# A change to a kernel

A Trainium2 kernel in raw Bass for eight cores. Each change is traced through the code before it is run; then its result is given, and at the end why.

## The inputs

The reference program's inputs, by name, type and shape, before any split over the cores:

~~~text
L0_attn_hidden_states: float32 [2, 1024, 256]
L0_attn_Wq: float32 [256, 256]
L0_attn_Wk: float32 [256, 64]
L0_attn_Wv: float32 [256, 64]
L0_attn_Wo: float32 [256, 256]
L0_ffn_w1: float32 [704, 256]
L0_ffn_w2: float32 [704, 256]
L0_ffn_w3: float32 [256, 704]
L1_attn_wq: float32 [2048, 256]
L1_attn_wk: float32 [512, 256]
L1_attn_wv: float32 [512, 256]
L1_attn_wo: float32 [256, 2048]
L1_ffn_w1: float32 [1024, 256]
L1_ffn_b1: float32 [1024]
L1_ffn_w2: float32 [256, 1024]
L1_ffn_b2: float32 [256]
~~~

## The kernel

This version passes the check below. Parts that the changes do not touch are left out, as marked.

~~~python
from contextlib import ExitStack
import numpy as np
import concourse.bass as bass
from concourse import mybir
F32 = mybir.dt.float32
F16 = mybir.dt.float16
U32 = mybir.dt.uint32
ALU = mybir.AluOpType
ACT = mybir.ActivationFunctionType
AX = mybir.AxisListType
CORES = 8
P = 128
B, S, DM = 2, 1024, 256
CPR = CORES // B
OWN = S // CPR
WIN = 32
SO = WIN + OWN
ROWS = (P, P, WIN)
COL0 = (WIN, WIN + P, 0)
NT = len(ROWS)
ORDER = (0, 2, 1)
NOWN = OWN // P
GROUPS = ((0, WIN + P), (WIN + P, SO))
GTILES = ((0, 2), (1,))
NG = len(GROUPS)
GN = GROUPS[0][1]
NK = S // P
KC = DM // P
EPS = 1e-5
BANK = 512
H0, KV0, D0 = 16, 4, 16
G0 = H0 // KV0
HD0 = H0 + KV0
QKV0 = (H0 + 2 * KV0) * D0
QD = 32
GQC = [G0 * (b - a) for a, b in GROUPS]
KV_ORDER = (0, 2, 1, 3)
PAIRS = H0 // 2
MT = [(g, j, i) for g in range(NG) for j in KV_ORDER for i in range(GQC[g] // P)]
NH = GQC[0] // P
GJ = [(g, j) for g in range(NG) for j in KV_ORDER]
NST = len(GJ) * NK
QTILES = -(-SO // P)
TW = 4 * D0
TMAX = 2 * D0
F0 = 704
FC0 = [P] * (F0 // P) + [F0 % P]
NF0 = len(FC0)
H1, KV1, D1 = 32, 8, 64
G1 = H1 // KV1
QB = 32
NQB = P // QB
LQ = NQB * G1 * QB
NM = NQB * G1
GP1 = KV1 // 2
NU = NOWN * GP1
NR = KV1 * D1
F1 = 1024
NF1 = F1 // P
U_PIECES = 8
MASKED = -60000.0
PROJ = [(0, None), (2, None)] + [(0, u) for u in range(GP1)] + [(1, None)] + [(1, GP1 + u) for u in range(GP1)]
NPJ = len(PROJ)
def build(nc, x_in, cos0, sin0, cos1, sin1, ident, pick, mask, wqkv0, wo0, w1, w2, w3,
          wq1, wk1, wv1, wo1, f1w1, f1b1, f1w2, f1b2, out):
    ctx = ExitStack()
    with ctx:
        def sb(name, shape, dt=F32):
            return ctx.enter_context(nc.sbuf_tensor(name, shape, dt))
        def sem(name):
            return ctx.enter_context(nc.semaphore(name))
        psum = ctx.enter_context(nc.psum_tensor("psum", [P, 8, BANK], F32))
        def bank(i):
            return psum[:, i, :]
        def bank16(i):
            return psum[:, i, :].bitcast(F16)
        def shared(name, words):
            area = sb(name, [P, words])
            def part():
                at = [0]
                def cut(cols, dt=F32):
                    n = cols if dt == F32 else cols // 2
                    a = area[:, at[0]:at[0] + n]
                    at[0] += n
                    assert at[0] <= words, (name, at[0], words)
                    return a if dt == F32 else a.bitcast(dt)
                return cut
            return part
        id32 = sb("id32", [P, P])
        id16 = sb("id16", [P, P], F16)
        pick_s = sb("pick_s", [P, P])
        mask16 = sb("mask16", [P, 2, LQ], F16)
        c0 = sb("c0", [P, NK, 8])
        s0 = sb("s0", [P, NK, 8])
        c1 = sb("c1", [P, NT, 32])
        s1 = sb("s1", [P, NT, 2, 32])
        wqkv0_s = sb("wqkv0_s", [P, KC, QKV0])
# ... lines 98 to 113 left out
        NLN = NK + 2 * NT + NOWN
# ... lines 115 to 125 left out
        KT1 = sb("KT1", [P, GP1, SO])
        area0 = shared("area0", 3 * NK * DM)
        cut = area0()
        xk = cut(NK * DM).rearrange("p (t d) -> p t d", t=NK)
        xkn = cut(NK * DM).rearrange("p (t d) -> p t d", t=NK)
        xkT = cut(KC * S).rearrange("p (k s) -> p k s", k=KC)
        cut = area0()
        Vb = cut(NOWN * NQB * GP1 * P).rearrange("p (b g d) -> p b g d", b=NOWN * NQB, g=GP1)
        NFR = 4
        gate = cut(NFR * GN).rearrange("p (r n) -> p r n", r=NFR)
        hhi = cut(8 * SO, F16).rearrange("p (f n) -> p f n", f=8)
        area1 = shared("area1", 7936)
        cut = area1()
        QTf = cut(PAIRS * SO, F16)
        QT = [QTf[:, PAIRS * a:PAIRS * b].rearrange("p (i s) -> p i s", i=PAIRS) for a, b in GROUPS]
        KT = cut(KV0 // 2 * S, F16).rearrange("p (i s) -> p i s", i=KV0 // 2)
        V0 = cut(NK * KV0 * QD).rearrange("p (t g d) -> p t g d", t=NK, g=KV0)
        PR = 4
        prob0 = cut(PR * G0 * GN).rearrange("p (r n) -> p r n", r=PR)
        cut = area1()
        sT = cut(2 * LQ).rearrange("p (r n) -> p r n", r=2)
        sE = cut(2 * LQ).rearrange("p (r n) -> p r n", r=2)
        PT = cut(2 * LQ).rearrange("p (r n) -> p r n", r=2)
# ... lines 149 to 152 left out
        sboth = cut(2 * NM).rearrange("p (r n) -> p r n", r=2)
        osum = sb("osum", [P, GN])
        area3 = shared("area3", 3200)
        cut = area3()
        QR = 3
        qk32 = cut(QR * HD0 * D0).rearrange("p (r h d) -> p r h d", r=QR, h=HD0)
        ropeA = cut(HD0 * 8).rearrange("p (h d) -> p h d", h=HD0)
        ropeB = cut(HD0 * 8).rearrange("p (h d) -> p h d", h=HD0)
        T16 = cut(QR * HD0 * TW, F16).rearrange("p (r h d) -> p r h d", r=QR, h=HD0)
        cut = area3()
        hid = cut(NFR * GN).rearrange("p (r n) -> p r n", r=NFR)
        hlo = cut(8 * SO, F16).rearrange("p (f n) -> p f n", f=8)
        on = sb("on", [P, KV0, SO])
        mneg = sb("mneg", [P, len(MT) + 2 * NH], F16)
        warm = sb("warm", [P, BANK], F16)
        vals = sb("vals", [P, NT, NR])
        less16 = sb("less16", [P, 2 * KC * F1 // U_PIECES], F16)
        area2 = shared("area2", 2 * KC * F0 + NF0 * DM + 2 * KC * F1)
        cut = area2()
        raw1 = cut(KC * F0)
        raw2 = cut(KC * F0)
        raw3 = cut(NF0 * DM)
        raw4 = cut(KC * F1)
        raw5 = cut(NF1 * DM)
        cut = area2()
        rA = cut(2 * NR).rearrange("p (r n) -> p r n", r=2)
        rB = cut(2 * NR).rearrange("p (r n) -> p r n", r=2)
        rot = cut(2 * NR).rearrange("p (r n) -> p r n", r=2)
        QT1 = cut(2 * G1 * P).rearrange("p (r c s) -> p r c s", r=2, c=G1)
        xk_loaded = [sem(f"xk_loaded{i}") for i in range(4)]
        ident_loaded = sem("ident_loaded")
        loaded = sem("loaded")
        rawt_loaded = sem("rawt_loaded")
        rawu_loaded = sem("rawu_loaded")
        x_loaded = sem("x_loaded")
        wo0_zeroed = sem("wo0_zeroed")
        wo0_loaded = sem("wo0_loaded")
        l1_loaded = sem("l1_loaded")
        wo1_loaded = sem("wo1_loaded")
        x_stored = sem("x_stored")
        id16_done = sem("id16_done")
        wzero = sem("wzero")
        absdone = sem("absdone")
        ones_done = sem("ones_done")
        sum_ready = sem("sum_ready")
        thr_done = sem("thr_done")
        qstep = sem("qstep")
        less_done = sem("less_done")
        u_done = sem("u_done")
        warm_zeroed = sem("warm_zeroed")
        pad_filled = sem("pad_filled")
        prep = sem("prep")
        vb_zeroed = sem("vb_zeroed")
        stat_done = sem("stat_done")
        var_ready = sem("var_ready")
        eps_added = sem("eps_added")
        rstd_ready = sem("rstd_ready")
        xn_ready = sem("xn_ready")
        xn_moved = sem("xn_moved")
        xT_ready = sem("xT_ready")
        qkv_ready = sem("qkv_ready")
        v0_out = sem("v0_out")
        rope_mul = sem("rope_mul")
        rope_done = sem("rope_done")
        hi_done = sem("hi_done")
        lo_done = sem("lo_done")
        qa_ready = sem("qa_ready")
        qb_ready = sem("qb_ready")
        kT_ready = sem("kT_ready")
        qa_moved = sem("qa_moved")
        qb_moved = sem("qb_moved")
        kT_moved = sem("kT_moved")
        half_ready = sem("half_ready")
        half_done = sem("half_done")
        comb_done = sem("comb_done")
        max_ready = sem("max_ready")
        max_done = sem("max_done")
        mrow_ready = sem("mrow_ready")
        mrow_moved = sem("mrow_moved")
        st_ready = sem("st_ready")
        exp_done = sem("exp_done")
        pv_done = sem("pv_done")
        osum_done = sem("osum_done")
        den_ready = sem("den_ready")
        orec_done = sem("orec_done")
        o_done = sem("o_done")
        wo_ready = sem("wo_ready")
        xa_res = sem("xa_res")
        hi2_done = sem("hi2_done")
        lo2_done = sem("lo2_done")
        up_ready = sem("up_ready")
        gate_done = sem("gate_done")
        hid_done = sem("hid_done")
        hhi_done = sem("hhi_done")
        hlo_done = sem("hlo_done")
        down_ready = sem("down_ready")
        xb_res = sem("xb_res")
        b2_done = sem("b2_done")
        xd_res = sem("xd_res")
        wh_done = sem("wh_done")
        wl_done = sem("wl_done")
        xh_done = sem("xh_done")
        xo_moved = sem("xo_moved")
        pj_ready = sem("pj_ready")
        pj_read = sem("pj_read")
        pj_rot = sem("pj_rot")
        tr_ready = sem("tr_ready")
        tr_moved = sem("tr_moved")
        vp_ready = sem("vp_ready")
        vp_moved = sem("vp_moved")
        vb_placed = [sem(f"vb_placed{i}") for i in range(NT)]
        sc_ready = sem("sc_ready")
        sT_done = sem("sT_done")
        mx_done = sem("mx_done")
        mb_done = sem("mb_done")
        sub_done = sem("sub_done")
        ex_done = sem("ex_done")
        sm_done = sem("sm_done")
        sb_done = sem("sb_done")
        rc_done = sem("rc_done")
        nrm_done = sem("nrm_done")
        pT_done = sem("pT_done")
        pv1_ready = sem("pv1_ready")
        pv1_moved = sem("pv1_moved")
        op_done = sem("op_done")
        xc_res = sem("xc_res")
        block = ctx.enter_context(nc.Block())
        dve, act, pe, pool = nc.vector, nc.scalar, nc.tensor, nc.gpsimd
        MM = pe.matmul
        LN_ORDER = [(0, t) for t in range(NK)] + [(1, 0), (1, 2), (2, 0), (2, 2), (1, 1), (2, 1), (3, 0), (3, 1)]
        def ln_index(use, t):
            return LN_ORDER.index((use, t))
        def ln_stats(e, use, t):
            i = ln_index(use, t)
            rows = P if use == 0 else ROWS[t]
            src = xk[:, t, :] if use == 0 else x[0:rows, t, :]
            dve.bn_stats(stats[0:rows, i, :], src).then_inc(stat_done, 1)
            e.wait_ge(stat_done, i + 1)
            dve.bn_aggr(mv[0:rows, i, :], stats[0:rows, i, :]).then_inc(var_ready, 1)
        def ln_pow(e, use, t, n=1):
            i = ln_index(use, t)
            rows = P if use == 0 else ROWS[t]
            r = rstd[0:rows, i:i + n]
            e.wait_ge(var_ready, i + n)
            pool.tensor_scalar(r, mv[0:rows, i:i + n, 1], EPS, None, ALU.add).then_inc(eps_added, n)
            e.wait_ge(eps_added, i + n)
            pool.tensor_tensor(r, r, mhalf[0:rows, 0:n], ALU.pow).then_inc(rstd_ready, n)
        def ln_norm(e, use, t):
            i = ln_index(use, t)
            rows = P if use == 0 else ROWS[t]
            e.wait_ge(rstd_ready, i + 1)
            if use >= 2:
                e.wait_ge(xn_moved, ln_index(use - 1, t) + 1)
            src, dst = (xk[:, t, :], xkn[:, t, :]) if use == 0 else (x[0:rows, t, :], xn[0:rows, t, :])
            dve.tensor_scalar(dst, src, mv[0:rows, i, 0:1], rstd[0:rows, i:i + 1], ALU.subtract, ALU.mult).then_inc(xn_ready, 1)
        def ln_turn(e, use, t, dst):
            rows = P if use == 0 else ROWS[t]
            src = xkn[:, t, :] if use == 0 else xn[0:rows, t, :]
            e.wait_ge(xn_ready, ln_index(use, t) + 1)
            for k in range(KC):
                last = pe.transpose(dst[:, k, :], src[:, k * P:(k + 1) * P], id32[0:rows, 0:rows])
            last.then_inc(xn_moved, 1)
        SUM_BANK = 7
        THR_OPS = 4
        SB = KV0 * NK
        EARLY_SLOTS = (
            "half half half half half max max row max max max max row max max max out max max row max max max out "
            "max max row max max max max out row max max max ").split()
        LATE_SLOTS = (
            "row out max max max out max row max max max out max row out out ").split()
        SINGLE = {("row", 0): 6, ("row", 5): 4, ("out", 3): 0, ("out", 4): 4, ("row", 6): 3, ("out", 5): 3, ("row", 7): 0,
                  ("out", 6): 1, ("out", 7): 6}
        slots = []
        pair = 0
        counts = {"half": 0, "max": NH, "row": 0, "out": 0}
        for kind in EARLY_SLOTS + LATE_SLOTS:
            late = len(slots) >= len(EARLY_SLOTS)
            if (kind, counts[kind]) in SINGLE:
                b = SINGLE[kind, counts[kind]]
            else:
                b = 0 if late else pair
                pair = 2 - pair
            slots.append((kind, counts[kind], b))
            counts[kind] += 1
        def max_tiles(r):
            return [m for m in range(len(MT)) if MT[m][0:2] == GJ[r]]
        nth = [[s[0] for s in slots[:n + 1]].count(kind) for n, (kind, _, _) in enumerate(slots)]
        def emptied(n):
            kind = slots[n][0]
            signal = {"half": half_done, "max": max_done, "row": mrow_moved, "out": o_done}[kind]
            return signal, nth[n] + (NH if kind == "half" else 0)
        def last_use(b, before):
            return max(n for n in range(before) if slots[n][2] == b)
        def half_bank(i):
            return 7 if i % 2 else 5
        def query_pieces(u):
            for g, (a, b) in enumerate(GROUPS):
                lo, hi = max(a, u * P), min(b, (u + 1) * P)
                if lo < hi:
                    yield g, lo - a, hi - a, lo - u * P
        def exp_count(step, part=0):
            return 2 * step + part if step < SB else 2 * SB + step - SB
        def half_rows(j):
            return slice(TW * (j // 2), TW * (j // 2) + TW)
        def max_row(j):
            return slice(TW * (j // 2) + TMAX, TW * (j // 2) + TMAX + 1)
        def head_pairs(j, first=0, n=G0):
            return slice(G0 * (j % 2) + first, G0 * (j % 2) + first + n)
        def paired(area, u, h0, h1):
            return area[:, u % QR, h0:h1, :].rearrange("p (i e) (r d) -> p e i r d", e=2, r=4)
        def by_half(area, u, h0, h1):
            return area[:, u % QR, h0:h1, :].rearrange("p (e i) d -> p e i d", e=2)
        def score_bank(step, part=0):
            return 4 + (2 * step + part) % 3 if step < SB else 5 + (step - SB) % 2
        def group_size(step):
            a, b = GROUPS[GJ[step // NK][0]]
            return b - a
        WO_BANK = {0: 2, 2: 3, 1: 4}
        TURN_BANK = (3, 5)
        UP_BANKS = ((4, 2), (6, 7))
        DOWN_BANK = {0: 3, 2: 4, 1: 7}
        def up_index(layer, g, f):
            return NF0 * g + f if layer == 0 else 2 * NF0 + NF1 * g + f
        def columns(layer, g):
            return GROUPS[g] if layer == 0 else (COL0[g], COL0[g] + P)
        def split_high(e, layer, g):
            a, b = columns(layer, g)
            src = bank(TURN_BANK[g] if layer == 0 else 2)[:, 0:KC * (b - a)].rearrange("p (k s) -> p k s", k=KC)
            e.wait_ge(xn_moved, ln_index(1, GTILES[g][-1]) + 1 if layer == 0 else ln_index(3, g) + 1)
            act.copy(xhi[:, :, a:b], src).then_inc(hi2_done, 1)
        def split_low(e, layer, g):
            a, b = columns(layer, g)
            src = bank(TURN_BANK[g] if layer == 0 else 2)[:, 0:KC * (b - a)].rearrange("p (k s) -> p k s", k=KC)
            e.wait_ge(hi2_done, 2 * layer + g + 1)
            dve.tensor_tensor(xlo[:, :, a:b], src, xhi[:, :, a:b], ALU.subtract).then_inc(lo2_done, 1)
# ... lines 388 to 401 left out
        def up1_bank(g, f):
            return UP1_BANKS[(NF1 * g + f) % len(UP1_BANKS)]
        def minus_max(e, engine, u):
            e.wait_ge(mb_done, u + 1)
            if u >= 2:
                e.wait_ge(pT_done, u - 1)
            engine.tensor_tensor(sE[:, u % 2, :].rearrange("p (m c) -> p m c", c=QB),
                                 sT[:, u % 2, :].rearrange("p (m c) -> p m c", c=QB),
                                 mboth[:, u % 2, :].unsqueeze(2).to_broadcast([P, NM, QB]), ALU.subtract).then_inc(sub_done, 1)
        def normalise(e, engine, u):
            e.wait_ge(rc_done, u + 1)
            v = sE[:, u % 2, :].rearrange("p (m c) -> p m c", c=QB)
            engine.tensor_tensor(v, v, sboth[:, u % 2, :].unsqueeze(2).to_broadcast([P, NM, QB]), ALU.mult).then_inc(nrm_done, 1)
        V_ORDER = (0, 2, 1)
        VP = tuple((q, part, ev) for q in range(NQB) for part in range(2) for ev in range(2))
        def value_moves(i):
            t = V_ORDER[i]
            first = NQB * t if t < NOWN else -1
            return [(q, part, ev, first + q + part) for q, part, ev in VP
                    if q < ROWS[t] // QB and 0 <= first + q + part < NOWN * NQB]
        V_MOVES = [16 * len(value_moves(i)) for i in range(NT)]
        RAW_W = [wk1_s[:]] + [wq1_s[:, :, g * NR:(g + 1) * NR] for g in range(GP1)]
        RAW_W.insert(2, wv1_s[:])
        V_PIECE = 2
        def weight_piece(u):
            g = None if u is None else u % GP1
            return 0 if g is None else (1 if g == 0 else g + 2)
        def weight_halves(n):
            if n == 0:
                return halves0[:, :, 0, :], halves0[:, :, 1, :]
            both = RAW_W[n - 1].bitcast(F16)
            return both[:, :, 0:NR], both[:, :, NR:2 * NR]
        def weight_high(e, n):
            if n == 0:
                e.wait_ge(l1_loaded, 16 * 6)
            else:
                e.wait_ge(wl_done, n)
            act.copy(weight_halves(n)[0], RAW_W[n]).then_inc(wh_done, 1)
        def weight_low(e, n):
            e.wait_ge(wh_done, n + 1)
            high, low = weight_halves(n)
            pool.tensor_tensor(low, RAW_W[n], high, ALU.subtract).then_inc(wl_done, 1)
        @block.sync
        def _(e):
            def loads(signal, *pairs):
                for dst, src in pairs:
                    e.dma_start(dst, src).then_inc(signal, 16)
            for i in range(4):
                loads(xk_loaded[i], (xk[:, 2 * i:2 * i + 2, :],
                                     x_in[2 * i * P:2 * (i + 1) * P, :].rearrange("(t p) d -> p t d", p=P)))
            for i in range(4):
                e.wait_ge(xk_loaded[i], 16)
            e.wait_ge(loaded, 16 * 3)
            loads(rawt_loaded,
                  (raw1.rearrange("p (k f) -> p k f", k=KC), w1.rearrange("(k p) f -> p k f", p=P)),
                  (raw2.rearrange("p (k f) -> p k f", k=KC), w2.rearrange("(k p) f -> p k f", p=P)),
                  (raw3.rearrange("p (k f) -> p k f", f=DM)[:, 0:5, :], w3[0:640, :].rearrange("(k p) f -> p k f", p=P)),
                  (raw3[0:64, 5 * DM:], w3[640:704, :]))
            loads(rawu_loaded,
                  (raw4.rearrange("p (k f) -> p k f", k=KC), f1w1.rearrange("(k p) f -> p k f", p=P)),
                  (raw5.rearrange("p (k f) -> p k f", f=DM), f1w2.rearrange("(k p) f -> p k f", p=P)))
            loads(x_loaded, (pick_s[:], pick), (x[:, 0:NOWN, :], x_in[WIN:SO, :].rearrange("(t p) d -> p t d", p=P)),
                  (x[0:WIN, NOWN, :], x_in[0:WIN, :]))
            e.wait_ge(wo0_zeroed, 1)
            for h in range(G0):
                loads(wo0_loaded, (wo0_s[QD * h:QD * h + D0, :, :],
                                   wo0.rearrange("(j h d) f -> h d j f", h=G0, d=D0)[h]))
            loads(l1_loaded,
                  (mask16[:].rearrange("p a n -> p (a n)"), mask),
                  (c1[:].rearrange("p t c -> p (t c)"), cos1),
                  (s1[:].rearrange("p t a c -> p (t a c)"), sin1),
                  (wk1_s[:], wk1.rearrange("(k p) f -> p k f", p=P)),
                  (wq1_s[:], wq1.rearrange("(k p) f -> p k f", p=P)),
                  (wv1_s[:], wv1.rearrange("(k p) f -> p k f", p=P)))
            loads(wo1_loaded,
                  (wo1_s[:], wo1.rearrange("(k p) f -> p k f", p=P)),
                  (b1c[:], f1b1),
                  (b2r[:], f1b2.rearrange("(a n) -> a n", a=1).to_broadcast([P, DM])))
            for i in range(NT):
                e.wait_ge(vp_moved, i + 1)
                if i == 0:
                    e.wait_ge(vb_zeroed, 1)
                for q, part, ev, b in value_moves(i):
                    quad = QB * (2 * part + ev)
                    loads(vb_placed[i], (Vb[quad:quad + QB, b, :, ev * D1:(ev + 1) * D1],
                                         vals[QB * q:QB * q + QB, i, :].rearrange("p (g e d) -> p g e d", e=2, d=D1)[:, :, ev, :]))
            for t in range(NOWN):
                e.wait_ge(xd_res, t + 1)
                e.dma_start(out[t * P:(t + 1) * P, :], x[:, t, :]).then_inc(x_stored, 16)
            e.wait_ge(x_stored, 16 * NOWN)
        @block.tensor
        def _(e):
            def queries(m):
                g, j, i = MT[m]
                return QT[g][half_rows(j), head_pairs(j), :].rearrange("p h s -> p (h s)")[:, i * P:(i + 1) * P]
            def keys(j, first, n):
                return KT[half_rows(j), j % 2, first:first + n]
            def half(m, second, b):
                j = MT[m][1]
                MM(bank(b), queries(m), keys(j, second * BANK, BANK), start=True, stop=True, tile_position=(TW * (j // 2), 0)
                   ).then_inc(half_ready, 1)
            e.wait_ge(warm_zeroed, 1)
            def keep_warm(n, b):
                for _ in range(n):
                    MM(bank(b), warm[:, 0:P], warm[:], start=True, stop=True)
            keep_warm(14, 7)
            e.wait_ge(ident_loaded, 16)
            def turn_keys(t):
                if t >= 2:
                    e.wait_ge(xT_ready, t - 1)
                ln_turn(e, 0, t, bank(t % 2)[:, 0:KC * P].rearrange("p (k s) -> p k s", k=KC))
            def qkv0(u):
                e.wait_ge(xT_ready, u + 1)
                if u >= 2:
                    e.wait_ge(rope_mul, u - 1)
                    e.wait_ge(v0_out, u - 1)
                if u == 0:
                    e.wait_ge(loaded, 16 * 3)
                first = 0 if u < QTILES else H0 * D0
                for k in range(KC):
                    last = MM(bank(2 + u % 2)[:, first:QKV0], xkT[:, k, u * P:(u + 1) * P], wqkv0_s[:, k, first:],
                              start=(k == 0), stop=(k == KC - 1))
                last.then_inc(qkv_ready, 1)
            def turn_qk(u):
                if u == 0:
                    e.wait_ge(id16_done, 1)
                e.wait_ge(lo_done, u + 1)
                groups = ((4, 0, 4, qa_ready, qa_moved), (5, 4, 8, qb_ready, qb_moved), (6, 8, 10, kT_ready, kT_moved))
                for o, i0, i1, ready, moved in groups[0 if u < QTILES else 2:]:
                    rows = min(P, SO - u * P) if o < 6 else P
                    if u >= 1:
                        e.wait_ge(moved, u)
                    for i in range(i0, i1):
                        last = pe.transpose(bank16(o)[:, (i - i0) * P:(i - i0) * P + rows],
                                            T16[0:rows, u % QR, 2 * i:2 * i + 2, :].rearrange("p e c -> p (e c)"), id16[0:rows, 0:rows])
                    last.then_inc(ready, 1)
            def first_half(i):
                if i == 0:
                    e.wait_ge(qa_moved, QTILES)
                    e.wait_ge(qb_moved, QTILES)
                    e.wait_ge(kT_moved, NK // 2)
                if i >= 2:
                    e.wait_ge(half_done, i - 1)
                half(i, 0, half_bank(i))
            def slot_ready(n):
                kind, which, b = slots[n]
                before = [] if kind == "row" and which == 0 else [m for m in range(n) if slots[m][2] == b or (b == 1 and slots[m][0:3:2] == ("max", 0))]
                if before:
                    signal, value = emptied(before[-1])
                    e.wait_ge(signal, value)
                if (kind, which) == ("row", 5):
                    e.wait_ge(exp_done, exp_count(SB))
                if (kind, which) in (("row", 6), ("out", 5)):
                    e.wait_ge(lo2_done, 1)
                if n == 0:
                    e.wait_ge(kT_moved, NK)
                    e.wait_ge(rope_mul, NK)
                    e.wait_ge(v0_out, NK)
            def key_maxima(n, part):
                kind, which, b = slots[n]
                j = MT[which][1]
                return MM(bank(b + part), queries(which), keys(j, part * BANK, BANK), start=True, stop=True, tile_position=(TW * (j // 2), 0))
            def slot(n):
                slot_ready(n)
                kind, which, b = slots[n]
                if kind == "half":
                    half(which, 1, b)
                elif kind == "max":
                    key_maxima(n, 0)
                    key_maxima(n, 1).then_inc(max_ready, 1)
                elif kind == "row":
                    if which == 0:
                        e.wait_ge(comb_done, 1)
                    else:
                        e.wait_ge(max_done, max_tiles(which)[-1] + 1 - NH)
                    at = max_row(GJ[which][1])
                    dst = psum[at, b, :].bitcast(F16)
                    for i, m in enumerate(max_tiles(which)):
                        last = MM(dst[:, i * P:(i + 1) * P], mneg[:, m:m + 1], id16[:],
                                  start=True, stop=True, is_transpose=True, tile_position=(0, at.start))
                    last.then_inc(mrow_ready, 1)
                else:
                    n = group_size(NK * which)
                    if which == 0:
                        e.wait_ge(x_loaded, 16 * 3)
                    e.wait_ge(osum_done, which + 1)
                    MM(bank(b)[:, 0:n], pick_s[:], osum[:, 0:n], start=True, stop=True).then_inc(den_ready, 1)
            def weight_totals():
                e.wait_ge(ones_done, 1)
                e.wait_ge(absdone, 6)
                e.wait_ge(half_done, NH)
                MM(bank(SUM_BANK)[:, 0:6], ones[:], wabs[:, 0:6], start=True, stop=False, skip_group_check=True)
                MM(bank(SUM_BANK)[:, 2:3], ones[:], wabs[:, 3:4], start=False, stop=True, skip_group_check=True).then_inc(sum_ready, 1)
            def scores0(step, part):
                r, kt = divmod(step, NK)
                g, j = GJ[r]
                if kt == 0 and part == 0:
                    e.wait_ge(mrow_moved, r + 1)
                used = [exp_count(n, i) for n in range(max(0, step - 2), step) for i in range(2 if n < SB else 1)
                        if score_bank(n, i) == score_bank(step, part)]
                if used:
                    e.wait_ge(exp_done, used[-1] + 1)
                first, heads = (2 * part, 2) if g == 0 else (0, G0)
                q = QT[g][half_rows(j), head_pairs(j, first, heads), :].rearrange("p h s -> p (h s)")
                MM(bank(score_bank(step, part))[:, 0:heads * group_size(step)], keys(j, kt * P, P), q,
                   start=True, stop=True, tile_position=(TW * (j // 2), 0)).then_inc(st_ready, 1)
            def products(step):
                r, kt = divmod(step, NK)
                n = group_size(step)
                if kt == 0:
                    if r >= 1:
                        e.wait_ge(osum_done, r)
                    else:
                        e.wait_ge(thr_done, THR_OPS)
                e.wait_ge(exp_done, exp_count(step + 1))
                for h in range(G0):
                    last = MM(psum[QD * h:QD * h + QD, 7, 0:n], V0[:, kt, GJ[r][1], :], prob0[:, step % PR, h * n:(h + 1) * n],
                              start=(kt == 0), stop=(kt == NK - 1), tile_position=(0, QD * h))
                last.then_inc(pv_done, 1)
            def out0(t, j):
                last = MM(bank(WO_BANK[t])[0:ROWS[t], 0:DM], on[:, j, COL0[t]:COL0[t] + ROWS[t]], wo0_s[:, j, :],
                          start=(j == 0), stop=(j == KV0 - 1))
                if j == KV0 - 1:
                    last.then_inc(wo_ready, 1)
            def turn0(g):
                a, b = GROUPS[g]
                dst = bank(TURN_BANK[g])[:, 0:KC * (b - a)].rearrange("p (k s) -> p k s", k=KC)
                for t in GTILES[g]:
                    ln_turn(e, 1, t, dst[:, :, COL0[t] - a:COL0[t] - a + ROWS[t]])
            def up0(g, f):
                a, b = GROUPS[g]
                n, size = up_index(0, g, f), FC0[f]
                if f == 0:
                    e.wait_ge(qstep, 3 * 4)
                    e.wait_ge(lo2_done, g + 1)
                    if g == 0:
                        e.wait_ge(o_done, KV0 + 1)
                if f >= 2:
                    e.wait_ge(hid_done, n - 1)
                o = bank(UP_BANKS[g][f % 2])[0:size, 0:2 * GN].rearrange("p (w s) -> p w s", w=2)
                for i, w in enumerate((t1, t2)):
                    for k in range(KC):
                        for part, xs in enumerate((xhi, xlo)):
                            last = MM(o[:, i, 0:b - a], w[:, k, f * P:f * P + size], xs[:, k, a:b],
                                      start=(k == 0 and part == 0), stop=(k == KC - 1 and part == 1))
                last.then_inc(up_ready, 1)
            def down0(t):
                g = 1 if t == 1 else 0
                if t == 0:
                    e.wait_ge(o_done, KV0 + 2)
                else:
                    e.wait_ge(hid_done, NF0 * (g + 1))
                for f, size in enumerate(FC0):
                    e.wait_ge(hlo_done, up_index(0, g, f) + 1)
                    for part, hs in enumerate((hhi, hlo)):
                        last = MM(bank(DOWN_BANK[t])[0:ROWS[t], 0:DM], hs[0:size, f, COL0[t]:COL0[t] + ROWS[t]], t3[0:size, f, :],
                                  start=(f == 0 and part == 0), stop=(f == NF0 - 1 and part == 1))
                last.then_inc(down_ready, 1)
            def turn_x(t):
                if t != ORDER[0]:
                    e.wait_ge(xo_moved, ORDER.index(t))
                if t == 1:
                    e.wait_ge(vp_moved, 2)
                ln_turn(e, 2, t, bank(2)[:, 0:KC * ROWS[t]].rearrange("p (k s) -> p k s", k=KC))
            def halves_product(o, t, piece):
                rows, cols = ROWS[t], slice(COL0[t], COL0[t] + ROWS[t])
                e.wait_ge(wl_done, piece + 1)
                high, low = weight_halves(piece)
                terms = [(xs, k, w) for k in range(KC) for xs, w in ((xqhi, high), (xqhi, low), (xqlo, high))]
                for i, (xs, k, w) in enumerate(terms):
                    last = MM(o[0:rows, :], xs[:, k, cols], w[:, k, :], start=(i == 0), stop=(i == len(terms) - 1))
                return last
            def project(n):
                t, u = PROJ[n]
                e.wait_ge(xo_moved, ORDER.index(t) + 1)
                if n < 2:
                    signal, value = emptied(last_use(n, len(slots)))
                    e.wait_ge(signal, value)
                else:
                    e.wait_ge(pj_read, n - 1)
                halves_product(bank(n % 2), t, weight_piece(u)).then_inc(pj_ready, 1)
            def attend(step, n=None):
                beside = n is not None and slots[n][0] == "max"
                if step < 0:
                    e.wait_ge(prep, 2)
                    scores0(0, 0)
                    scores0(0, 1)
                else:
                    if step + 1 < NST:
                        scores0(step + 1, 0)
                    if beside:
                        slot_ready(n)
                        last = key_maxima(n, 0)
                    if step + 1 < SB:
                        scores0(step + 1, 1)
                    if beside:
                        key_maxima(n, 1).then_inc(max_ready, 1)
                    if step >= 2 and step % 2 == 0:
                        products(step - 2)
                        products(step - 1)
                if n is not None and not (beside and step >= 0):
                    slot(n)
            def out0_early(g):
                if g == 0:
                    e.wait_ge(wo0_loaded, 16 * G0)
                    signal, value = emptied(last_use(2, len(slots)))
                    e.wait_ge(signal, value)
                else:
                    e.wait_ge(xb_res, 2)
                e.wait_ge(o_done, KV0 * (g + 1) - 1)
                for j in range(KV0 - 1):
                    for t in GTILES[g]:
                        out0(t, j)
            def out0_last(g):
                e.wait_ge(o_done, KV0 * (g + 1))
                for t in GTILES[g]:
                    out0(t, KV0 - 1)
            def turn_heads(n):
                rows = ROWS[PROJ[n][0]]
                if n >= 1:
                    e.wait_ge(tr_moved, n)
                e.wait_ge(pj_rot, n + 1)
                for c in range(4):
                    last = pe.transpose(bank(3)[:, c * P:c * P + rows], rot[0:rows, n % 2, c * P:(c + 1) * P], id32[0:rows, 0:rows])
                last.then_inc(tr_ready, 1)
            def values(i):
                t = V_ORDER[i]
                if i >= 1:
                    e.wait_ge(vp_moved, i)
                else:
                    e.wait_ge(xo_moved, 2)
                if t == 1:
                    e.wait_ge(xo_moved, NT)
                halves_product(bank(2), t, V_PIECE).then_inc(vp_ready, 1)
            def scores(u):
                s, gp = u // GP1, u % GP1
                n = [m for m in range(NPJ) if PROJ[m][1] == u][0]
                e.wait_ge(tr_moved, n + 1)
                if u >= 2:
                    e.wait_ge(sT_done, u - 1)
                elif u == 0:
                    e.wait_ge(xa_res, NT)
                else:
                    e.wait_ge(lo2_done, 2)
                o = 4 + u % 2
                MM(bank(o)[:, 0:LQ], id16[:], mask16[:, 1 if s == 0 else 0, :], start=True, stop=False, skip_group_check=True)
                for q in range(NQB):
                    for part in range(2):
                        k0 = (NQB * s + q + 1 - part) * QB
                        for ev in range(2):
                            quad = 32 * (2 * part + ev)
                            rows = slice(ev * D1, (ev + 1) * D1)
                            last = MM(psum[quad:quad + 32, o, q * P:(q + 1) * P], KT1[rows, gp, k0:k0 + QB],
                                      QT1[rows, u % 2, :, q * QB:(q + 1) * QB],
                                      start=False, stop=True, tile_position=(ev * D1, quad), skip_group_check=True)
                last.then_inc(sc_ready, 1)
            def outputs(u):
# ... lines 759 to 768 left out
                for q in range(NQB):
                    o = bank(6).rearrange("p (h s) -> p h s", h=G1)[:, :, q * QB:(q + 1) * QB]
                    last = MM(o, Vb[:, NQB * s + q, gp, :],
                              PT[:, u % 2, q * P:(q + 1) * P].rearrange("p (h s) -> p h s", h=G1), start=True, stop=True)
                last.then_inc(pv1_ready, 1)
            def out1(u):
# ... lines 775 to 781 left out
                for h in range(G1):
                    last = MM(bank(7)[:, s * DM:(s + 1) * DM], OT1[:, u % 2, h, :], wo1_s[:, G1 * gp + h, :],
                              start=(gp == 0 and h == 0), stop=(gp == GP1 - 1 and h == G1 - 1))
                last.then_inc(op_done, 1)
            def turn1(t):
                if t:
                    e.wait_ge(lo2_done, 2 + t)
                ln_turn(e, 3, t, bank(2)[:, 0:KC * P].rearrange("p (k s) -> p k s", k=KC))
            def up1(t, f):
# ... lines 791 to 794 left out
                if n == 0:
                    e.wait_ge(u_done, U_PIECES)
                    e.wait_ge(pj_read, NPJ)
                    e.wait_ge(tr_moved, NPJ)
                if n >= len(UP1_BANKS):
                    e.wait_ge(gate_done, 2 * NF0 + n - len(UP1_BANKS) + 1)
                for k in range(KC):
                    for part, xs in enumerate((xhi, xlo)):
                        last = MM(bank(up1_bank(t, f))[:, 0:P], u1[:, k, f * P:(f + 1) * P], xs[:, k, a:b],
                                  start=(k == 0 and part == 0), stop=(k == KC - 1 and part == 1))
                last.then_inc(up_ready, 1)
            def down1(t):
                a, b = columns(1, t)
                e.wait_ge(sT_done, NU)
                for f in range(NF1):
                    e.wait_ge(hlo_done, up_index(1, t, f) + 1)
                    for part, hs in enumerate((hhi, hlo)):
                        last = MM(bank(4 + t)[:, 0:DM], hs[:, f, a:b], u2[:, f, :],
                                  start=(f == 0 and part == 0), stop=(f == NF1 - 1 and part == 1))
                last.then_inc(down_ready, 1)
            for n in range(3):
# ... lines 816 to 987 left out
        def _(e):
# ... lines 989 to 1002 left out
            def move_keys(t):
                e.wait_ge(xn_moved, t + 1)
                act.copy(xkT[:, :, t * P:(t + 1) * P],
                         bank(t % 2)[:, 0:KC * P].rearrange("p (k s) -> p k s", k=KC)).then_inc(xT_ready, 1)
# ... lines 1007 to 1030 left out
            def move_qb(u):
                e.wait_ge(qb_ready, u + 1)
                for g, a, b, r in query_pieces(u):
                    last = act.copy(QT[g][:, G0:2 * G0, a:b],
                                    bank16(5)[:, 0:G0 * P].rearrange("p (i s) -> p i s", i=G0)[:, :, r:r + b - a])
                last.then_inc(qb_moved, 1)
            def row(r):
                g, j = GJ[r]
                b = [s[2] for s in slots if s[0:2] == ("row", r)][0]
                e.wait_ge(mrow_ready, r + 1)
                src = psum[max_row(j), b, :].bitcast(F16)[:, 0:GQC[g]]
                act.copy(QT[g][max_row(j), head_pairs(j), :], src.rearrange("p (h s) -> p h s", h=G0)).then_inc(mrow_moved, 1)
            def output_sums(r):
                n = group_size(NK * r)
                e.wait_ge(pv_done, (r + 1) * NK)
                if r >= 1:
                    e.wait_ge(o_done, r)
                act.copy(osum[:, 0:n], bank(7)[:, 0:n]).then_inc(osum_done, 1)
            def exps0(step):
                g = GJ[step // NK][0]
                n = (2 if g == 0 else G0) * group_size(step)
                for part in range(2 - g):
# ... lines 1053 to 1057 left out
            def gates(g, f):
                n, size = up_index(0, g, f), FC0[f]
                a, b = GROUPS[g]
                e.wait_ge(up_ready, n + 1)
                if n >= NFR:
                    e.wait_ge(hid_done, n - NFR + 1)
                act.activation(gate[0:size, n % NFR, 0:b - a], bank(UP_BANKS[g][f % 2])[0:size, 0:b - a], ACT.Tanh, scale=0.5
                               ).then_inc(gate_done, 1)
            def move_x(t):
                e.wait_ge(xn_moved, ln_index(2, t) + 1)
                act.copy(xqhi[:, :, COL0[t]:COL0[t] + ROWS[t]],
                         bank(2)[:, 0:KC * ROWS[t]].rearrange("p (k s) -> p k s", k=KC)).then_inc(xh_done, 1)
# ... lines 1070 to 1080 left out
            def move_values(i):
                rows = ROWS[V_ORDER[i]]
                e.wait_ge(vp_ready, i + 1)
                act.copy(vals[0:rows, i, :], bank(2)[0:rows, :]).then_inc(vp_moved, 1)
            def exps(u):
                e.wait_ge(sub_done, u + 1)
                act.activation(sE[:, u % 2, :], sE[:, u % 2, :], ACT.Exp, scale=float(D1) ** -0.5).then_inc(ex_done, 1)
            def move_outputs(u):
                e.wait_ge(pv1_ready, u + 1)
                if u >= 2:
                    e.wait_ge(op_done, u - 1)
                act.copy(OT1[:, u % 2, :, :], bank(6).rearrange("p (h s) -> p h s", h=G1)).then_inc(pv1_moved, 1)
            def gelus(t, f):
                n = up_index(1, t, f)
                e.wait_ge(up_ready, n + 1)
                if n >= NFR:
                    e.wait_ge(hlo_done, n - NFR + 1)
                act.activation(hid[:, n % NFR, 0:P], bank(up1_bank(t, f))[:, 0:P], ACT.Gelu, bias=b1c[:, f:f + 1]).then_inc(gate_done, 1)
# ... lines 1099 to 1237 left out
        def _(e):
            def half_max(i, second, b):
                e.wait_ge(half_ready, NH * second + i + 1)
                with nc.allow_low_precision(reason="a stabiliser: the same rounded value is in numerator and denominator"):
                    at = len(MT) + NH * second + i
                    dve.tensor_reduce(mneg[:, at:at + 1], bank(b), AX.X, ALU.max, negate=True).then_inc(half_done, 1)
            dve.memset(ones[:], 1.0).then_inc(ones_done, 1)
            dve.memset(wo0_s[:], 0.0).then_inc(wo0_zeroed, 1)
            def thresholds():
                e.wait_ge(sum_ready, 1)
                for row, sign in enumerate((1.0, -1.0)):
                    dve.tensor_scalar(thr[:, row, 0:3], bank(SUM_BANK)[:, 0:3], sign * 0.5 / (DM * F0), sign * 0.5e-8, ALU.mult, ALU.add
                                      ).then_inc(thr_done, 1)
                    dve.tensor_scalar(thr[:, row, 3:5], bank(SUM_BANK)[:, 4:6], sign / (DM * F1), 0.7, ALU.mult, ALU.mult
                                      ).then_inc(thr_done, 1)
            def key_stats(t):
                e.wait_ge(xk_loaded[t // 2], 16)
                ln_stats(e, 0, t)
# ... lines 1256 to 1277 left out
            def move_qa(u):
                e.wait_ge(qa_ready, u + 1)
                for g, a, b, r in query_pieces(u):
                    last = dve.tensor_copy(QT[g][:, 0:G0, a:b],
                                           bank16(4)[:, 0:G0 * P].rearrange("p (i s) -> p i s", i=G0)[:, :, r:r + b - a])
                last.then_inc(qa_moved, 1)
            def move_k(u):
                e.wait_ge(kT_ready, u + 1)
                dve.tensor_copy(KT[:, :, u * P:(u + 1) * P],
                                bank16(6)[:, 0:KV0 // 2 * P].rearrange("p (i s) -> p i s", i=KV0 // 2)).then_inc(kT_moved, 1)
            def first_half_max(i):
                half_max(i, 0, half_bank(i))
            def empty(n):
                kind, which, b = slots[n]
                if kind == "half":
                    half_max(which, 1, b)
                    if which == NH - 1:
                        e.wait_ge(half_done, 2 * NH)
                        first = len(MT)
                        dve.tensor_tensor(mneg[:, 0:NH], mneg[:, first:first + NH], mneg[:, first + NH:first + 2 * NH],
                                          ALU.min).then_inc(comb_done, 1)
                elif kind == "max":
                    e.wait_ge(max_ready, nth[n])
                    with nc.allow_low_precision(reason="a stabiliser: the same rounded value is in numerator and denominator"):
                        dve.tensor_reduce(mneg[:, which:which + 1], psum[:, b:b + 2, :], AX.XY, ALU.max,
                                          negate=True).then_inc(max_done, 1)
                elif kind == "out":
                    g, j = GJ[which]
                    first, end = GROUPS[g]
                    e.wait_ge(den_ready, which + 1)
                    if which >= 1:
                        e.wait_ge(o_done, which)
                    inverse = bank(b)[:, 0:end - first]
                    dve.reciprocal(inverse, inverse).then_inc(orec_done, 1)
                    e.wait_ge(orec_done, which + 1)
                    dve.tensor_tensor(on[:, j, first:end], osum[:, 0:end - first], inverse, ALU.mult).then_inc(o_done, 1)
            def residual(use, t, src, done):
                dve.tensor_tensor(x[0:ROWS[t], t, :], src, x[0:ROWS[t], t, :], ALU.add).then_inc(done, 1)
            def hidden(g, f):
                n, size = up_index(0, g, f), FC0[f]
                a, b = GROUPS[g]
                e.wait_ge(gate_done, n + 1)
                if n >= NFR:
                    e.wait_ge(hlo_done, n - NFR + 1)
                dve.scalar_tensor_tensor(hid[0:size, n % NFR, 0:b - a], gate[0:size, n % NFR, 0:b - a], 1.0,
                                         bank(UP_BANKS[g][f % 2])[0:size, GN:GN + b - a], ALU.add, ALU.mult).then_inc(hid_done, 1)
            def after_down0(i):
                t = ORDER[i]
                e.wait_ge(down_ready, i + 1)
                rows = x[0:ROWS[t], t, :]
                dve.scalar_tensor_tensor(rows, bank(DOWN_BANK[t])[0:ROWS[t], 0:DM], 0.5, rows, ALU.mult, ALU.add).then_inc(xb_res, 1)
                e.wait_ge(xb_res, i + 1)
                ln_stats(e, 2, t)
            def after_out0(t):
                e.wait_ge(wo_ready, ORDER.index(t) + 1)
                if t == ORDER[0]:
                    e.wait_ge(x_loaded, 16 * 3)
                residual(1, t, bank(WO_BANK[t])[0:ROWS[t], 0:DM], xa_res)
                e.wait_ge(xa_res, ORDER.index(t) + 1)
                ln_stats(e, 1, t)
# ... lines 1338 to 1354 left out
            def move_low(t):
                e.wait_ge(xh_done, ORDER.index(t) + 1)
                cols = slice(COL0[t], COL0[t] + ROWS[t])
                dve.tensor_tensor(xqlo[:, :, cols], bank(2)[:, 0:KC * ROWS[t]].rearrange("p (k s) -> p k s", k=KC),
                                  xqhi[:, :, cols], ALU.subtract).then_inc(xo_moved, 1)
            def both_parts(dst, src, u, op, done):
                own, before = src[0:64, u % 2, :], src[64:P, u % 2, :]
                dve.tensor_tensor(dst[0:64, u % 2, :], own, before, op)
                dve.tensor_tensor(dst[64:P, u % 2, :], own, before, op).then_inc(done, 1)
            def turn_max(u):
# ... lines 1365 to 1368 left out
                e.wait_ge(sT_done, u + 1)
                dve.tensor_reduce(smax[:, u % 2, :], sT[:, u % 2, :].rearrange("p (m c) -> p m c", c=QB), AX.X, ALU.max
                                  ).then_inc(mx_done, 1)
                e.wait_ge(mx_done, u + 1)
                both_parts(mboth, smax, u, ALU.max, mb_done)
            def denominators(u):
                e.wait_ge(ex_done, u + 1)
# ... lines 1376 to 1383 left out
            def turn_back(u):
                e.wait_ge(nrm_done, u + 1)
                if u >= 2:
                    e.wait_ge(pv1_ready, u - 1)
                dve.transpose(PT[:, u % 2, :], sE[:, u % 2, :]).then_inc(pT_done, 1)
            def after_out1(t):
                e.wait_ge(op_done, GP1 * (t + 1))
                residual(3, t, bank(7)[:, t * DM:(t + 1) * DM], xc_res)
                e.wait_ge(xc_res, t + 1)
                ln_stats(e, 3, t)
# ... lines 1394 to 1405 left out
            def after_down1(t):
                e.wait_ge(down_ready, NT + t + 1)
                e.wait_ge(b2_done, t + 1)
                residual(4, t, bank(4 + t)[:, 0:DM], xd_res)
# ... lines 1410 to 1558 left out
        def _(e):
            pool.memset(mhalf[:], -0.5)
            pool.memset(warm[:].bitcast(U32), 0).then_inc(warm_zeroed, 1)
            pool.memset(wabs[:], 0.0).then_inc(wzero, 1)
            pool.memset(V0[:, :, :, D0 + 1:QD], 0.0).then_inc(prep, 1)
# ... lines 1564 to 1575 left out
            def qk_low(u):
                e.wait_ge(hi_done, u + 1)
                if u < QTILES:
                    q16 = paired(T16, u, 0, H0)
                    pool.tensor_tensor(q16[:, :, :, 3, :], by_half(qk32, u, 0, H0), q16[:, :, :, 0, :], ALU.subtract)
                k16 = paired(T16, u, H0, HD0)
                pool.tensor_tensor(k16[:, :, :, 1, :], by_half(qk32, u, H0, HD0), k16[:, :, :, 0, :], ALU.subtract).then_inc(lo_done, 1)
# ... lines 1583 to 1597 left out
            def zero_values():
                e.wait_ge(qkv_ready, NK)
                pool.memset(Vb, 0.0).then_inc(vb_zeroed, 1)
            def rotate(n):
                rows = ROWS[PROJ[n][0]]
                e.wait_ge(pj_read, n + 1)
                if n >= 2:
                    e.wait_ge(tr_ready, n - 1)
                pool.tensor_tensor(rot[0:rows, n % 2, :], rA[0:rows, n % 2, :], rB[0:rows, n % 2, :], ALU.add).then_inc(pj_rot, 1)
            def add_bias(t):
                e.wait_ge(wo1_loaded, 16 * 3)
                e.wait_ge(xn_ready, ln_index(3, t) + 1)
                pool.tensor_tensor(x[:, t, :], x[:, t, :], b2r[:], ALU.add).then_inc(b2_done, 1)
# ... lines 1611 to 1660 left out
def tables(chunk):
# ... lines 1662 to 1670 left out
    def tiles(table):
        t = np.zeros((P, NT, table.shape[1]), np.float32)
        for i in range(NT):
            t[0:ROWS[i], i] = table[COL0[i]:COL0[i] + ROWS[i]]
        return t.reshape(P, -1)
    def packed(table):
        return np.ascontiguousarray(table.reshape(NK, P, -1).transpose(1, 0, 2).reshape(P, -1))
    key, query = np.arange(QB)[:, None], np.arange(QB)[None, :]
    own = np.where(key <= query, 0.0, MASKED)
    before = np.where(key >= query, 0.0, MASKED)
# ... lines 1681 to 1690 left out
def kernel(**inputs):
# ... lines 1692 to 1705 left out
    for c in range(CORES):
        row, chunk = divmod(c, CPR)
        x_in = np.roll(a["L0_attn_hidden_states"][row], WIN - OWN * chunk, axis=0)
        cores.append({"x_in": np.ascontiguousarray(x_in), **tables(chunk), **weights})
    nc = bacc.Bacc("TRN2", target_bir_lowering=False, num_devices=CORES)
    args = [nc.dram_tensor(k, v.shape, mybir.dt.from_np(v.dtype), kind="ExternalInput").ap() for k, v in cores[0].items()]
    out = nc.dram_tensor("out_0", (OWN, DM), F32, kind="ExternalOutput").ap()
# ... lines 1713 to 1716 left out
~~~

## The check

Each version is built for the chip and then run in the instruction-level simulator with its race detector on. The run must end, and the outputs must be finite and agree with the reference within bounds. A version can fail by a data race, a semaphore race, a deadlock, NaN or inf, wrong values, a read of memory that it has not written, or a refusal by the build. The simulator fills memory that was never written with NaN and refuses most reads of bytes that still belong to an earlier tile.

## Change 1, to the kernel above

~~~diff
--- before.py
+++ after.py
@@ -34,7 +34,7 @@
 QKV0 = (H0 + 2 * KV0) * D0
 QD = 32
 GQC = [G0 * (b - a) for a, b in GROUPS]
-KV_ORDER = (0, 2, 1, 3)
+KV_ORDER = (0, 1, 2, 3)
 PAIRS = H0 // 2
 MT = [(g, j, i) for g in range(NG) for j in KV_ORDER for i in range(GQC[g] // P)]
 NH = GQC[0] // P
@@ -504,6 +504,10 @@
             def keep_warm(n, b):
                 for _ in range(n):
                     MM(bank(b), warm[:, 0:P], warm[:], start=True, stop=True)
+            def fill_other_half(j, n, b, first=0):
+                at = TW * (1 - j // 2)
+                MM(psum[:, b, first:first + n], warm[at:at + TW, 0:P], warm[at:at + TW, 0:n], start=True, stop=True,
+                   tile_position=(at, 0), skip_group_check=True)
             keep_warm(14, 7)
             e.wait_ge(ident_loaded, 16)
             def turn_keys(t):
@@ -543,6 +547,7 @@
                 if i >= 2:
                     e.wait_ge(half_done, i - 1)
                 half(i, 0, half_bank(i))
+                fill_other_half(MT[i][1], BANK, i % 2)
             def slot_ready(n):
                 kind, which, b = slots[n]
                 before = [] if kind == "row" and which == 0 else [m for m in range(n) if slots[m][2] == b or (b == 1 and slots[m][0:3:2] == ("max", 0))]
@@ -566,6 +571,7 @@
                 kind, which, b = slots[n]
                 if kind == "half":
                     half(which, 1, b)
+                    fill_other_half(MT[which][1], BANK, b + 1)
                 elif kind == "max":
                     key_maxima(n, 0)
                     key_maxima(n, 1).then_inc(max_ready, 1)
@@ -687,13 +693,20 @@
                     scores0(0, 0)
                     scores0(0, 1)
                 else:
+                    alone = not beside and step + 1 < NST and (step < NK or step % NK not in (1, 2))
+                    j = GJ[min(step + 1, NST - 1) // NK][1]
+                    spare = (GN, 2 * GN) if step + 1 < SB else (GN, BANK - GN)
                     if step + 1 < NST:
                         scores0(step + 1, 0)
+                    if alone:
+                        fill_other_half(j, spare[1], 7, spare[0])
                     if beside:
                         slot_ready(n)
                         last = key_maxima(n, 0)
                     if step + 1 < SB:
                         scores0(step + 1, 1)
+                        if alone:
+                            fill_other_half(j, spare[1], 7, spare[0])
                     if beside:
                         key_maxima(n, 1).then_inc(max_ready, 1)
                     if step >= 2 and step % 2 == 0:
~~~

### Trace

1. The hunks in order.
   - `KV_ORDER` goes from (0, 2, 1, 3) to (0, 1, 2, 3), which reorders `MT` and `GJ`.
   - `fill_other_half(j, n, b, first)` is new: a K=64 matmul of zeros from `warm`, row tile 64 or 0, all 128 output partitions, bank `b`, `start=True, stop=True`.
   - `first_half(i)` adds a fill in bank `i % 2`.
   - `half` slots add a fill in bank `b + 1`.
   - `attend` adds up to two fills in bank 7, from column `GN`, under `alone`.

2. Constants. `WIN=32, OWN=256, SO=288`, `GROUPS = ((0,160),(160,288))`, `GQC = [640, 512]`, `NH = 5`, `len(MT) = 4*5 + 4*4 = 36`, `NST = 8*8 = 64`, `SB = 32`, `GN = 160`.

3. Does the new order break a consumer of `GJ`? The first five tiles of `MT` are still (0, 0, i), so `half` uses j=0 as before. `out0_early` waits `o_done` for `KV0*(g+1) - 1`, then reads `on[:, j]` for j = 0, 1, 2. The first three heads finished are now 0, 1, 2 (before: 0, 2, 1), the same set, and `out0_last` takes j=3. Row r waits for the maxima of `max_tiles(r)`, which is computed from `GJ`, and writes `QT[g][max_row(j), head_pairs(j), :]`. Heads 0 and 1 share partition 32 but have pair columns 0:4 and 4:8, so a row written for j=0 does not touch bytes read for j=1. The reorder is consistent.

4. Are the fill's operands legal? `warm` is [128, 512] F16, zeroed by `pool.memset(warm[:].bitcast(U32), 0)` and awaited by `e.wait_ge(warm_zeroed, 1)` at the head of the PE stream. Stationary and moving slices both start at partition 0 or 64, matching `tile_position=(at, 0)`. Widths are 512, 320 or 352; bank 7 columns reach 160+320 = 480 or 160+352 = 512. Each output stays in one bank. Nothing is unwritten or out of range.

5. Fills of the `half` slots: slots 0 to 4 use banks 0, 2, 0, 2, 0, and the fills use 1, 3, 1, 3, 1. Slot 0 waits `kT_moved` NK, `rope_mul` NK and `v0_out` NK, so the readers of banks 1 and 3 from the projection phase have finished. No engine reads the fills. The next writers of those banks are PE matmuls of slots 5 and 6, issued later on the same queue. One question stays: row tile 64 writes bank 1 or 3 and row tile 0 writes it later. Slot 4's fill in bank 1 is followed by slot 5's maxima in banks 2 and 3 and only then by slot 6's in 0 and 1. Same-bank writes are not adjacent there, and the Trainium skill's PSUM page makes only simultaneous access from different row tiles a collision.

6. Fills of `first_half`: banks 0 and 1 are those of `turn_keys`, read by ACT in `move_keys`. The printed waits at i=0 are `qa_moved` 3, `qb_moved` 3 and `kT_moved` 4. The printed lines do not show whether these alone prove that `move_keys(6)` and `move_keys(7)` are over. `qkv0(u)` waits `xT_ready` for u+1, so a call after `qkv0(7)` would be ordered. The lines that interleave these calls (816 to 987) are left out, so this point is undecided.

7. Bank 7 against its readers. `output_sums(r)` on ACT reads `bank(7)[:, 0:n]` after the last product of round r, issued in `attend(8r+8)`. An `osum_done` wait is in `products(8r+8)`, issued in `attend(8r+10)` after the fills of that step. `alone` excludes `step % NK` of 1 and 2 from step 8 on, and at remainder 0 the fills come before `products(8r+6)` and `products(8r+7)`. So ACT's read meets no fill. Before step 2, DVE's `thresholds` reads bank 7 and the `thr_done` wait stands only in `products(0)`. Any fills at steps 0, 1 and 2 precede it. Whether an earlier `max_done` wait orders them depends on the left-out DVE sequence; undecided.

8. Bank 7 against its own accumulation. `products` writes `psum[QD*h:QD*h+QD, 7, 0:n]` with `start=(kt == 0), stop=(kt == NK - 1)`: four quadrants, columns 0:160 or 0:128, one group open from kt=0 to kt=7. The group spans attends: kt 0,1 at step 8r+2, kt 2,3 at 8r+4, kt 4,5 at 8r+6, kt 6,7 at 8r+8. The fill uses disjoint columns, 160 upward, so its zeros do not land on the sums. Does disjointness in columns suffice?

9. It does not. By the same page, a matmul that begins a group clears the written bits over the whole 2 KiB bank on every quadrant it writes, leaving data in place, and a later matmul without that flag overwrites where the bit is clear. The fill has `start=True` and writes `psum[:, b, ...]`, all four quadrants of bank 7. `skip_group_check=True` says nothing about the bits.

10. Example, if `attend(11)` is alone (11 % 8 = 3): step 10 has issued `products(8)` and `products(9)`, kt 0 and 1 of round 1. Step 11's fills clear the bits of columns 0:160 as well. Step 12's `products(10)` has kt=2, `start=False`; its bits are clear, so it overwrites the sums of kt 0 and 1. A fill at step 16 comes before `products(14)`, and would leave only kt 6 and 7. A late step gives the same: with 59 % 8 = 3, fills there discard kt 0 and 1 of round 7.

11. Are such steps certain to occur? `beside` needs a `max` slot. There are 36 - 5 = 31 such maxima, so at least 33 of the 64 steps are not beside. Remainders 1 and 2 from step 8 remove at most 14 and the last step one, leaving at least 18 alone. Any fills at steps 0, 1 and 2 come before any product. Every other allowed step, remainders 3 to 7 and 0, lies between a round's first and last products. So at least 15 steps clear an open group, whatever the hidden slot assignment.

12. What becomes of the result? `osum` carries numerators and denominators, both from the surviving key tiles. `pick_s` and the reciprocal then normalise over a subset of the 1024 keys. The values stay finite, but the attention output is that of a truncated key set, and it enters the residual through `out0`.

13. Weighing: the cleared bits in bank 7 are certain on every schedule and raise no error on the way. The possible bank conflicts of steps 6 and 7 rest on left-out lines and rank below. The reorder and the operand shapes hold. The forecast is a run that finishes with finite outputs outside the bounds.

Verdict before the run: it gives wrong values (chance of passing: 6 in 100).

### Result

The version failed with a data race.

~~~text
PsumBankConflict: PSUM bank conflict (core 0): PE WRITE(psum) and the earlier PE WRITE(psum) both use PSUM bank 0, partitions 0-31, and nothing orders them: the earlier instruction is PE instruction #96 and engine PE is only synchronized with PE instructions through #94. PSUM collision: two Tensor Engine matmuls from different row tiles (stationary operands at SBUF partitions 64 and 0, tiling mode 64x128) write the same PSUM bank quadrant (partitions 0-127 and 0-127) without ordering. The PE array runs different row tiles of one tiling mode concurrently; on trn2 this is NRT error 1004 (PSUM_COLLISION) at 4 or more fp32 columns per matmul and silently wrong sums at 1-2 columns.
Prior Instruction I-285 :  PE Matmult out=[dt.float32@psum_set:[[4096, 128], [1, 512]]] in=[dt.float16@warm_set+32768:[[512, 64], [1, 512]], dt.float16@warm_set+32768:[[512, 64], [1, 128]]] start_tensor_calc=True stop_tensor_calc=True tile_size=(64, 128) tile_position=(64, 0) 
Current Instruction I-291 :  PE Matmult wait:S[v0_out]>=8 out=[dt.float32@psum_set:[[4096, 128], [1, 512]]] in=[dt.float16@area1_set+2816:[[15872, 64], [1, 512]], dt.float16@area1_set:[[15872, 64], [1, 128]]] start_tensor_calc=True stop_tensor_calc=True tile_size=(64, 128) tile_position=(0, 0)  update:S[half_ready]++1
~~~

## Trying a fix

The earlier write I-285 reads `warm` from partition 64 and fills bank 0; the current I-291 reads `area1` from partition 0 and is slot 0's `half(0, 1, 0)`, waiting on `v0_out`. `first_half(4)` likely made that fill: 4 % 2 is bank 0. The fill follows its `half`, whose count cannot cover it, and slot 0 waits for no `half_done`. The same tail position leaves slot 3's fill of bank 3 and slot 4's fill of bank 1 open to slots 5 and 6. Repair: fill before the counted half, and let slot 0 wait for `half_done` NH. In bank 7 the fills also change row tile at step 47 without a wait, their `start=True` clears open sums (steps 8 to 10), and before step 3 nothing printed orders them after `thresholds`.

~~~diff
--- before.py
+++ after.py
@@ -507,5 +507,5 @@
             def fill_other_half(j, n, b, first=0):
                 at = TW * (1 - j // 2)
-                MM(psum[:, b, first:first + n], warm[at:at + TW, 0:P], warm[at:at + TW, 0:n], start=True, stop=True,
+                MM(psum[:, b, first:first + n], warm[at:at + TW, 0:P], warm[at:at + TW, 0:n], start=(first == 0), stop=True,
                    tile_position=(at, 0), skip_group_check=True)
             keep_warm(14, 7)
@@ -547,6 +547,6 @@
                 if i >= 2:
                     e.wait_ge(half_done, i - 1)
+                fill_other_half(MT[i][1], BANK, i % 2)
                 half(i, 0, half_bank(i))
-                fill_other_half(MT[i][1], BANK, i % 2)
             def slot_ready(n):
                 kind, which, b = slots[n]
@@ -560,4 +560,5 @@
                     e.wait_ge(lo2_done, 1)
                 if n == 0:
+                    e.wait_ge(half_done, NH)
                     e.wait_ge(kT_moved, NK)
                     e.wait_ge(rope_mul, NK)
@@ -571,6 +572,6 @@
                 kind, which, b = slots[n]
                 if kind == "half":
+                    fill_other_half(MT[which][1], BANK, b + 1)
                     half(which, 1, b)
-                    fill_other_half(MT[which][1], BANK, b + 1)
                 elif kind == "max":
                     key_maxima(n, 0)
@@ -694,6 +695,7 @@
                     scores0(0, 1)
                 else:
-                    alone = not beside and step + 1 < NST and (step < NK or step % NK not in (1, 2))
                     j = GJ[min(step + 1, NST - 1) // NK][1]
+                    alone = (not beside and 2 < step < NST - 1 and (step < NK or step % NK not in (1, 2))
+                             and GJ[(step - 1) // NK][1] // 2 == j // 2)
                     spare = (GN, 2 * GN) if step + 1 < SB else (GN, BANK - GN)
                     if step + 1 < NST:
~~~

Each fill of banks 0, 1 and 3 now precedes a counted half that later row-tile-0 writers wait for. Bank 7 fills keep the written bits, start after `thr_done`, and pause around each change of row tile, so the sums survive. The new wait in slot 0 could deadlock only if left-out DVE work before `first_half_max(4)` needs a later PE step, which slot 2's wait makes unlikely. A remaining risk is an unseen reader or order in the left-out lines. Chance of passing: 77 in 100.

The patched version passed the check.

The pass confirms that the reported pair is ordered; the patched version was not run on a chip. This cures the fault with real waits. Slot 0 gives up overlap with the maxima of the first halves, and bank 7 loses its fills at steps 0 to 2, 15, 16, 31, 32, 47 and 48 wherever those were `alone`. No run tested the bank 7 hunks apart, and that `first_half(4)` made the fill stays a likely reading.

## Why change 1 failed

The Trainium skill's PSUM page decides it: different row tiles may not write one bank at the same time, and software has to order them. Before the change the first halves wrote only banks 5 and 7, so slot 0 in bank 0 needed no wait for them. Slots 5 and 6 waited through `emptied(n)` for the counted halves of slots 3 and 4. The fills bring another row tile into these banks, and a fill issued after the counted half has no count and no reader of its own, so these waits do not cover it.

Bank 7 had a second fault. A matmul with `start=True` clears the written bits of its whole bank on the quadrants it writes, so the next `products` of an open round overwrites its sums. `start=(first == 0)` leaves those bits alone.

On a chip, at 4 or more columns an overlap raises error 1004. Whether these two overlap in time was not run.

The trace in hindsight. The forecast was wrong about which fault shows. Step 6 weighed the bank 0 fills only against ACT's reads in `move_keys` and did not set them against slot 0's `half`. Step 5 listed banks 0, 2, 0, 2, 0 for the half slots, and `half` prints `tile_position=(TW * (j // 2), 0)`, so the pair was visible. Step 13 weighed only the possible bank conflicts of steps 6 and 7, and this pair was not among them.

Step 5 also closed the row tile question with "not adjacent", though distance on the queue is no wait: `half_done` covers the half's matmul, and not the fill issued after it.

Step 8 missed that the bank 7 fills change row tile where `j` crosses between 0 or 1 and 2 or 3; the patched version leaves the fills out there.

Steps 9 to 12, the cleared bits, follow the PSUM page, but no run reached or tested them. The patched version lacks that fault.

To carry over. When a change adds matmuls in another row tile, list every matmul, earlier or later, from a different row tile that writes the same PSUM bank and quadrant, and find for each pair a semaphore wait before the later one that covers the earlier one; queue order does not serve there.
